# A change to a kernel

A Trainium2 kernel in raw Bass. Each change is traced through the code before it is run; then its result is given, and at the end why.

## The inputs

The reference program's inputs, by name, type and shape:

~~~text
x: float32 [6250, 256]
src: int32 [200000]
dst: int32 [200000]
L0_gnn_W: float32 [256, 256]
L0_gnn_b: float32 [256]
L0_mix_Wqkv: float32 [768, 256]
L0_mix_ln1_g: float32 [256]
L0_mix_ln1_b: float32 [256]
L0_mix_W1: float32 [256, 256]
L0_mix_b1: float32 [256]
L0_mix_W2: float32 [256, 256]
L0_mix_b2: float32 [256]
L0_mix_ln2_g: float32 [256]
L0_mix_ln2_b: float32 [256]
L0_ffn_gate_w: float32 [256, 8]
L0_ffn_gate_b: float32 [8]
L0_ffn_w1: float32 [8, 256, 1024]
L0_ffn_b1: float32 [8, 1024]
L0_ffn_w2: float32 [8, 1024, 256]
L0_ffn_b2: float32 [8, 256]
~~~

## The kernel

This version passes the check below. Parts that the changes do not touch are left out, as marked.

~~~python
from contextlib import ExitStack
import numpy as np
import concourse.bass as bass
from concourse import mybir
from concourse.alu_op_type import AluOpType as ALU
F32 = mybir.dt.float32
F16 = mybir.dt.float16
BF16 = mybir.dt.bfloat16
I32 = mybir.dt.int32
I16 = mybir.dt.int16
ACTF = mybir.ActivationFunctionType
AX = mybir.AxisListType
N = 6250
D = 256
E = 200000
NT = 49
LAST = N - 48 * 128
EP, EC = 125, 1600
NR = 12493
PT = 25
# ... lines 21 to 24 left out
PAIR = 2
N_GATHER = 22
PSUB = (10, 10, 10, 10, 10, 10, 4)
NX, NF, CAP = 8, 1024, 977
RW = 272
ST = 8
SLAST = CAP - 7 * 128
PARTS = ((0, 1, 2, 3), (4,), (5, 6, 7))
# ... lines 33 to 38 stand in the diff
GROUPS = [list(range(4 * g, 4 * g + 4)) for g in range(11)] + [[44, 45, 46], [47, 48]]
ORDER_M = 'gfmohcdb'
VNORM = 2000
EARLY = 8
GCOST = 1.8
ORD = 0
SLACK_W = 1000
MID = 4
IF_TAIL = 1000
EPS = 1e-5
HUGE = 10 ** 6
C_ID, C_TRI, C_BD, C_E977, C_DESC, C_TOK, C_IOTA, C_2G, C_SEL, C_TILE = 0, 128, 256, 388, 396, 404, 453, 581, 606, 608
C_END = 633
class Lines:
    def __init__(self):
        self.times, self.T, self.dma, self.only = {}, None, 0, None
class Line:
    def __init__(self, lines, eng, sem):
        self.lines, self.eng, self.sem, self.n, self.seen, self.t = lines, eng, sem, 0, {}, 0
    def wait(self, w):
# ... lines 59 to 65 left out
        self.t = max(self.t, at(self.lines, w))
        if self.seen.get(sem.num, 0) < v and self.lines.only in (None, self):
            self.eng.wait_ge(sem, v)
            self.seen[sem.num] = v
    def do(self, waits, fn, ns=80):
        self.wait(waits)
        self.n += 1
        self.t += ns
        if self.lines.only in (None, self):
            fn(self.eng).then_inc(self.sem, 1)
        self.lines.times[self.sem.num, self.n] = self.t + 120
        return (self.sem, self.n)
    def raw(self, waits, fn):
        self.wait(waits)
        if self.lines.only in (None, self):
            fn(self.eng)
    def dma(self, waits, fn, lane, ns=60, busy=300):
        self.wait(waits)
        lane.n += 16
        self.t += ns
        if self.lines.only in (None, self):
            fn(self.eng).then_inc(lane.sem, 16)
        if busy is not None:
            self.lines.dma = max(self.t + 1300, self.lines.dma) + busy
        self.lines.times[lane.sem.num, lane.n] = self.lines.dma + 900 if busy is not None else self.t + 3500
        return (lane.sem, lane.n)
# ... lines 92 to 113 left out
def latest(*waits):
    last, rest = {}, list(waits)
# ... lines 116 to 122 left out
def at(lines, w):
    if not w:
        return 0
    if isinstance(w, int):
        return w
    if isinstance(w, list):
        return max(at(lines, v) for v in w)
    return lines.times.get((w[0].num, w[1]), 0)
# ... lines 131 to 133 left out
def run(lines, streams, background=()):
    while any(st.steps for st in streams):
# ... lines 136 to 156 left out
def bcast(ap, shape):
    return ap.to_broadcast(shape)
def build(nc, x, src, dst, gW, gb, wqkvT, ln1g, ln1b, cols, w1T, w2T, b2, ln2g, ln2b,
          gw, gateb, ew1, eb1, ew2, eb2, cst, sel, out):
    es = ExitStack()
    with es:
        def sb(name, shape, dt=F32):
# ... lines 164 to 170 left out
        cd = nc.dram_tensor("cd", (E,), I32).ap()
        buf = nc.dram_tensor("moebuf", (NX * CAP, RW), F32).ap()
        lines = Lines()
        V, A, T, G, S = (Line(lines, e, sem(n)) for e, n in (
            (nc.vector, "vec"), (nc.scalar, "act"), (nc.tensor, "pe"), (nc.gpsimd, "pool"), (nc.sync, "sp")))
        lines.T = T
        CS = sb("cs", [128, C_END])
        idf = CS[:, C_ID:C_ID + 128]
        twog = CS[:, C_2G:C_2G + PT]
# ... lines 180 to 183 left out
        ones32 = sb("ones32", [128, 128])
        onesb = sb("onesb", [65, 128], BF16)
        iotaE = sb("iotaE", [128, 128, 12], F16)
        R1 = sb("r1", [128, 12544])
        R2 = sb("r2", [128, 12544])
        R3 = sb("r3", [128, 12544])
# ... lines 190 to 192 left out
        wq16 = sb("wq16", [128, 2, 2, 768], F16)
        dI = R1[:, 0:EC + 1].bitcast(I32)
        sI = R1[0:EP, 1712:1712 + EC].bitcast(I32)
        cmI = R1[0:EP, 3424:3424 + EC].bitcast(I32)
        cm16 = cmI.bitcast(I16).rearrange("p (c h) -> p c h", h=2)
        unI = R1[:, 11610:11610 + EC // 2].bitcast(F16)
        cmp5 = R1[:, 5136:7636].rearrange("p (t c) -> p t c", t=PT)
        A16 = R1[:, 7800:9400].bitcast(F16).rearrange("p (t c) -> p t c", t=PT)
        T16, T16n, D16 = (R1[:, c:c + 101].bitcast(F16).rearrange("p (h c) -> p h c", h=2) for c in (9400, 9502, 9604))
        scrI = R1[:, 9706:9906].bitcast(I32)
        s1t = R1[0:EP, 9906:9906 + PT]
        hh = R1[:, 9932:9933]
        iota16 = R1[:, 9940:10004].bitcast(F16)
        dif = R1[:, 10010:10010 + EC].bitcast(I32)
        Gt = R1[:, :].bitcast(F16).rearrange("p (j c) -> p j c", j=NT)
        X = R2[:, :].rearrange("p (j c) -> p j c", j=NT)
# ... lines 209 to 218 left out
        U = g4(R2[:, take(1024):o])
# ... lines 220 to 230 left out
        wgf = k2(R3[:, 642:1154])
        wg16 = R3[:, 1154:1666].bitcast(F16).rearrange("p (h k f) -> p h k f", h=2, k=2)
        wqf = k2(R3[:, 1666:3202])
# ... lines 234 to 264 left out
        W = R4[:, 0:128 * PT].bitcast(I32).rearrange("p (t c) -> p t c", t=PT)
# ... lines 266 to 279 left out
        w2 = sb("w2", [128, 2, D])
        gws = sb("gws", [128, 2, NX])
        BD = sb("BD", [128, 2, 132])
        g1r = sb("g1r", [128, D])
        g2r = sb("g2r", [128, D])
        b2r = sb("b2r", [128, D])
        gbr = sb("gbr", [128, D])
# ... lines 287 to 289 left out
        mv = sb("mv", [128, NT, 2])
        st6 = sb("st6", [128, 8, 6])
        tbl = sb("tbl", [128, 10, NT])
        tb = {k: tbl[:, i, :] for i, k in enumerate(("ve", "r", "deg", "dinv", "gs", "dsc", "epv", "t0", "nm", "t1"))}
        nti = sb("nti", [128, NT], I32)
        nti2 = sb("nti2", [128, NT], I32)
        ptb = sb("ptb", [128, 8, PT])
        idx2 = sb("idx2", [128, PT], I32)
        sm = sb("sm", [128, 32])
        srow = sb("srow", [1, 112])
        smi = sb("smi", [1, 50], I32)
        flg = sb("flg", [1, 1], I32)
        cnt = sb("cnt", [1, 8], I32)
        flb = sb("flb", [128, 1])
        scl = sb("scl", [128, 6])
# ... lines 305 to 307 left out
        nb = sb("nb", [128, 3, 4])
        nt4 = sb("nt4", [128, 3, 4])
        nti4 = sb("nti4", [128, 3, 4], I32)
        zd = [sb(f"zd{i}", [128, 8]) for i in range(2)]
        gt = sb("gt", [128, 4, 4, 8])
        gt4 = sb("gt4", [128, 6, 4])
        oh16 = sb("oh16", [128, 4, 8], F16)
# ... lines 315 to 328 stand in the diff
            t = V.do([waits, V.do([waits], lambda e: e.memset(b[:, 0:n], 0.0))], lambda e: e.tensor_copy(h[:, 0:n], f[:, 0:n]), 200)
            for p in (0, 32, 64):
                yield [t]
                t = V.do([t], lambda e: e.tensor_copy(b[p:p + m, 0:n], h[p:p + m, 0:n]), 140)
                if p < 64:
                    yield [t]
                    t = V.do([t], lambda e: e.tensor_tensor(f[:, 0:n], f[:, 0:n], h[:, 0:n], ALU.subtract), 336)
# ... lines 336 to 338 left out
        def nv(n):
            return 70 + int(1.04 * n)
        def nh(n):
            return 70 + int(0.52 * n)
        def na(n, ap=0):
            return 60 + int(0.84 * n) + 93 * ap
        def n4(n):
            return max(110, int(1.68 * n))
        def n1(n):
            return max(27, int(0.42 * n))
        l_c, l_s, l_w, l_wq, l_wg = (lane(n) for n in ("l_c", "l_s", "l_w", "l_wq", "l_wg"))
        l_z = [lane(f"l_z{i}") for i in range(3)]
        l_e, l_e2, l_cd = lane("l_e"), lane("l_e2"), lane("l_cd")
        l_x = [lane(f"l_x{i}") for i in range(7)]
# ... lines 353 to 364 stand in the diff
                t_xl.append(S.dma([], lambda e: e.dma_start(
                    X[:, 8 * i:8 * i + 8, :], x[1024 * i:1024 * (i + 1), :].rearrange("(j p) c -> p j c", p=128)), l_x[i],
                    busy=2900))
# ... lines 368 to 373 stand in the diff
               V.do([], lambda e: e.tensor_copy(tri16[:, :], CS[:, C_TRI:C_TRI + 128])),
               V.do([], lambda e: e.memset(ones16[:, :], 1.0)),
               V.do([], lambda e: e.memset(ones32[:, :], 1.0)),
               V.do([], lambda e: e.memset(onesb[:, :], 1.0)),
               V.do([], lambda e: e.memset(sm[:, :], 0.0)),
               V.do([], lambda e: e.memset(ohs[:, :], 0.0))]
# ... lines 380 to 393 stand in the diff
            load_x0(i)
        t_sel = A.dma([], lambda e: e.dma_start(SEL, sel), l_s, busy=700)
        for dstt, srct in ((w1, w1T), (w2, w2T), (gws, gw)):
            A.dma([], lambda e: e.dma_start(dstt[:, :, :], wk(srct)), l_w)
        A.dma([], lambda e: e.dma_start(colp[:, :, :], cols), l_w)
        for t_, v in ((g1r, ln1g), (g2r, ln2g), (b2r, ln2b), (gbr, gb)):
            A.dma([], lambda e: e.dma_start(t_[:, :], v.partition_broadcast(128)), l_w)
# ... lines 401 to 404 left out
        t_w = A.dma([], lambda e: e.dma_start(eb1s[:, :, :], eb1), l_w, busy=3500)
        tI1, tI2 = scrI[0:EP, 0:100], scrI[0:EP, 100:200]
        d16 = dI[0:EP, 0:EC].rearrange("p (a b) -> p a b", b=16)[:, :, 0]
        V.do([t_d], lambda e: e.tensor_scalar(tI1, d16, 63, None, ALU.bitwise_and))
        t1 = V.do([], lambda e: e.tensor_scalar(tI2, d16, 8128, None, ALU.bitwise_and))
        t3 = V.do([], lambda e: e.tensor_copy(hh[0:EP, :], dI[0:EP, 0:1]))
        V.do([t1], lambda e: e.tensor_copy(T16[0:EP, 1, 0:100], tI1))
        V.do([], lambda e: e.tensor_copy(T16[0:EP, 0, 0:100], tI2))
        t1 = V.do([t3], lambda e: e.tensor_scalar(hh[0:EP, :], hh[0:EP, :], 0.5, None, ALU.mult))
        t1 = V.do([t1], lambda e: e.memset(hh[0:1, :], -1.0))
        V.do([], lambda e: e.memset(T16[0:EP, 0, 100:101], 0.0))
        t2 = V.do([], lambda e: e.tensor_copy(T16[0:EP, 1, 100:101], CS[0:EP, C_TOK:C_TOK + 1]))
        t1 = V.do([t1], lambda e: e.tensor_scalar(s1t, CS[0:EP, C_TILE:C_TILE + PT], -1.0, hh[0:EP, 0:1], ALU.mult, ALU.add))
        t2 = V.do([t2], lambda e: e.tensor_scalar(T16n[0:EP, :, :], T16[0:EP, :, :], -1.0, None, ALU.mult))
        for h in range(2):
            T.do([t2, t_c], lambda e: e.matmul(P[0][0:EP, 101 * h:101 * h + 101], id16[0:EP, 0:EP], T16[0:EP, h, :], start=True, stop=False))
# ... lines 421 to 478 stand in the diff
                for k in range(2):
                    tb1 = T.do([t_w, fp[3]], lambda e: e.matmul(
                        P[3][:, 200 + 4 * fc:201 + 4 * fc], w1[:, k, 128 * fc:128 * fc + 128], colp[:, k, 1:2],
                        start=k == 0, stop=k == 1))
            for fc in range(2):
                fp[3] = V.do([tb1], lambda e: e.tensor_tensor(
                    colp[:, fc, 3:4], P[3][:, 200 + 4 * fc:201 + 4 * fc], colp[:, fc, 2:3], ALU.add))
# ... lines 486 to 489 left out
        dgc = sb("dgc", [128, 4, PT])
        junk = [sb(f"junk{i}", [128, 128], F16) for i in range(4)]
        last_junk = [None] * 4
        ntwog = ptb[:, 0, :]
        t_ng = V.do([t_csl], lambda e: e.tensor_scalar(ntwog, twog, -1.0, -0.5, ALU.mult, ALU.add))
        def counts_stream():
            for t_ in range(PT):
                yield lambda: [ind[t_ // 5]] if t_ // 5 in ind else None
                yield room()
                t = last_junk[t_ % 2] = V.do([ind[t_ // 5], last_junk[t_ % 2]], lambda e: e.tensor_scalar(
                    junk[t_ % 2][:, :], W16[:, t_, :, 1], twog[:, t_:t_ + 1], 0.0, ALU.is_lt, ALU.add, accum_out=dgc[:, 0, t_:t_ + 1]), 265)
                jk = 2 + t_ % 2
                ta = last_junk[jk] = A.do([ind[t_ // 5], last_junk[jk], t_ng], lambda e: e.activation(
                    junk[jk][:, :], W16[:, t_, :, 1], ACTF.Sign, bias=ntwog[:, t_:t_ + 1], accum_out=dgc[:, 1, t_:t_ + 1]), 293)
            flow["cn"] = [t, ta]
            t_cn = V.do([ta], lambda e: e.tensor_scalar(dgc[:, 1, :], dgc[:, 1, :], -0.5, 64.0, ALU.mult, ALU.add))
# ... lines 506 to 512 stand in the diff
                t_uns = T.do([t_un, fp[0]], lambda e: e.matmul(
                    P[0][0:100, 256:257], unI[0:EP, c:c + 100], ones16[0:EP, 0:1], start=c == 0, stop=c + 100 == EC))
            for h in range(2):
                n = PT - h
                o_ = P[0][:, 32 * h:32 * h + n]
                T.do([t, t_sel, fp[0]], lambda e: e.matmul(o_, SEL[:, 128 * h:128 * h + 128], dgc[:, 2, 0:n], start=True, stop=False), 60)
                T.do([t], lambda e: e.matmul(o_, SEL[:, 256 + 128 * h:384 + 128 * h], dgc[:, 3, 0:n], start=False, stop=False), 60)
                T.do([t], lambda e: e.matmul(o_, SEL[:, 258 + 128 * h:386 + 128 * h], ptb[:, 6, 0:n], start=False, stop=h == 0), 60)
                if h:
                    T.do([t], lambda e: e.matmul(o_, SEL[:, 514:642], ptb[:, 6, 1:PT], start=False, stop=True), 60)
            for h in range(2):
                t = T.do([ts_], lambda e: e.matmul(P[0][0:1, 64 + 32 * h:64 + 32 * h + PT], CS[:, C_SEL + h:C_SEL + h + 1],
                                                 ptb[:, 6, :], start=True, stop=True))
            yield [t_cn]
            t_ = V.do([t_cn], lambda e: e.tensor_tensor(ptb[:, 5, :], W16[:, :, 127, 1], twog, ALU.subtract))
            t_ = V.do([t_], lambda e: e.tensor_scalar(ptb[:, 5, :], ptb[:, 5, :], 1.0, None, ALU.is_le))
            t_ = V.do([], lambda e: e.tensor_scalar(ptb[:, 4, :], ptb[:, 2, :], float(NR - 1), None, ALU.is_lt))
            t_ = V.do([t_], lambda e: e.tensor_tensor(ptb[:, 7, :], ptb[:, 5, :], ptb[:, 4, :], ALU.mult))
            t_ = V.do([t_], lambda e: e.tensor_reduce(sm[:, 4:5], ptb[:, 7, :], AX.X, ALU.add))
            yield [t, t_]
            V.do([t], lambda e: e.tensor_copy(sm[0:100, 3:4], P[0][0:100, 256:257]))
            t_ = V.do([(V.sem, V.n)], lambda e: e.tensor_tensor(sm[:, 5:6], sm[:, 4:5], sm[:, 3:4], ALU.add))
            t = T.do([t_], lambda e: e.matmul(P[0][0:1, 128:129], sm[:, 5:6], ones32[:, 0:1], start=True, stop=True))
            yield [t]
            V.do([t], lambda e: e.tensor_scalar(deg[:, 0:NT:2], P[0][:, 0:PT], 1.0, None, ALU.add))
            t_deg = V.do([], lambda e: e.tensor_scalar(deg[:, 1:NT:2], P[0][:, 32:32 + PT - 1], 1.0, None, ALU.add))
            V.do([], lambda e: e.tensor_copy(srow[:, 0:NT:2], P[0][0:1, 64:64 + PT]))
            V.do([], lambda e: e.tensor_copy(srow[:, 1:NT:2], P[0][0:1, 96:96 + PT - 1]))
# ... lines 541 to 547 stand in the diff
            t = V.do([t], lambda e: e.tensor_scalar(srow[:, 107:108], srow[:, 106:107], float(CAP_E), None, ALU.is_gt))
            t = V.do([t], lambda e: e.tensor_tensor(srow[:, 108:109], srow[:, 107:108], srow[:, 110:111], ALU.add))
            t_f = V.do([t], lambda e: e.tensor_scalar(srow[:, 109:110], srow[:, 108:109], 0.0, 20000.0, ALU.is_gt, ALU.mult))
            flow["fl"] = V.do([t_f], lambda e: e.tensor_copy(flg[:, :], srow[:, 109:110]))
            flow["sb"] = V.do([], lambda e: e.tensor_scalar(smi[0:1, 0:NT], srow[:, 0:NT], float(E - CAP_E), None, ALU.min))
# ... lines 553 to 573 stand in the diff
            j = len(x_next)
            return [flow["ln", j // 8], fr] if j < NT and ("ln", j // 8) in flow else None
        def g_gate():
            j = len(g_next)
            return [t_xt[j], flow["gs"]] if j < NT and j in t_xt and "fb" in flow and "wg" in flow else None
        def tile_stream(i):
            bk = (0, 2, 3, 7)[i]
            xb = xnb[i]
            fr = None
            if i == 0:
                yield lambda: [] if "fb" in flow else None
            while len(g_next) < NT:
                yield lambda: [fp[bk], g_gate()] if g_gate() else [fp[bk], x_gate(fr)] if x_gate(fr) else (
                    [] if len(g_next) == NT else None)
                if g_gate():
                    j = len(g_next)
                    g_next.append(j)
                    for k in range(2):
                        for a, b in PASSES:
                            t = T.do([t_xt[j], fp[bk], flow["wg"]], lambda e: e.matmul(
                                P[bk][:, 0:256], xnT[:, j, a, k, :], wg16[:, b, k, :],
                                start=k == 0 and a == 0 and b == 0, stop=k == 1 and a == 1), 107)
                    yield [t]
                    th = A.do([t, flow["gs"], flow["cn"], t_cd], lambda e: e.activation(
                        Gt[:, j, 0:D], P[bk][:, 0:256], ACTF.Copy, scale=tb["gs"][:, j:j + 1]), na(256, 1))
                    yield [th]
                    g_done[j] = fp[bk] = V.do([th], lambda e: e.scalar_tensor_tensor(
                        Gt[:, j, D:2 * D], P[bk][:, 0:256], tb["gs"][:, j:j + 1], Gt[:, j, 0:D], ALU.mult, ALU.subtract), nv(320))
                elif x_gate(fr):
                    j = len(x_next)
                    x_next.append(j)
                    if j < 12:
                        tx = A.do([flow["ln", j // 8], fr], lambda e: e.activation(
                            xb, X[:, j, :], ACTF.Identity, bias=tb["nm"][:, j:j + 1], scale=tb["r"][:, j:j + 1]), na(256, 2))
                    else:
                        tx = G.do([flow["ln", j // 8], fr], lambda e: e.tensor_scalar(
                            xb, X[:, j, :], tb["r"][:, j:j + 1], tb["nm"][:, j:j + 1], ALU.mult, ALU.add), 540)
                    yield [tx, fp[bk]]
                    for k in range(2):
                        fr = T.do([tx, fp[bk]], lambda e: e.transpose(
                            P[bk][:, 128 * k:128 * k + 128], xb[:, 128 * k:128 * k + 128], idf), 109)
                    yield [fr]
                    th = A.do([fr], lambda e: e.activation(
                        xnT[:, j, 0, :, :], k2(P[bk][:, 0:256]), ACTF.Copy, scale=1024.0), na(256))
                    yield [th]
                    t_xt[j] = fp[bk] = V.do([th], lambda e: e.scalar_tensor_tensor(
                        xnT[:, j, 1, :, :], k2(P[bk][:, 0:256]), 1024.0, xnT[:, j, 0, :, :], ALU.mult, ALU.subtract), nv(256))
        def gd_stream():
            for i in range(7):
                js = range(7 * i, 7 * i + 7)
                yield lambda: [g_done[j] for j in js] if all(j in g_done for j in js) else None
                t_gd.append(S.dma([g_done[j] for j in js], lambda e: e.dma_start(
                    gd[896 * i:896 * (i + 1), :].rearrange("(j p) c -> p j c", p=128), Gt[:, 7 * i:7 * i + 7, :]), l_g[i], busy=2550))
            flow["G"] = t_gd[-1]
# ... lines 628 to 639 left out
        def decode_stream():
# ... lines 641 to 646 left out
            for q in range(13):
                ts = range(2 * q, min(2 * q + 2, PT))
                n = len(ts)
                sl = slice(ts[0], ts[-1] + 1)
# ... lines 651 to 660 left out
                tk = V.do([tq, ti], lambda e: e.scalar_tensor_tensor(f2(tK16), f2(tI), 2.0, f2(tQ), ALU.mult, ALU.add), nv(256))
# ... lines 662 to 681 left out
        def kv_stream(i):
# ... lines 683 to 688 left out
            t1 = V.do([], lambda e: e.memset(v1[i][:, :, 128:129], 1.0))
# ... lines 690 to 721 left out
        def q_stream(i):
# ... lines 723 to 729 left out
            while len(q_next) < 26:
# ... lines 731 to 734 left out
                if not (all(j in t_xt for j in tiles) and "wq" in flow and at(lines, fr_q) <= lines.T.t):
# ... lines 736 to 740 left out
                for k in range(2):
                    for a, b in PASSES:
                        tq = T.do([fr_q, flow["wq"], [t_xt[j] for j in tiles]], lambda e: e.matmul(
                            P[bk][:, 0:n].rearrange("p (j n) -> p j n", j=nt), wq16[:, b, k, 128 * fc:128 * fc + 128],
# ... lines 745 to 750 left out
                yield room(A)
                A.do([tq, fr_qe, flow["qi"]], lambda e: e.activation(qE[i][:, 0:n], P[bk][:, 0:n], ACTF.Exp, scale=qi), na(n, 1))
                fr_q = A.do([], lambda e: e.activation(qR[i][:, 0:n], P[bk][:, 0:n], ACTF.Relu, scale=qi), na(n, 1))
                yield [fr_q, fr_qo]
                yield room()
                fr_qe = V.do([fr_q, fr_qo], lambda e: e.scalar_tensor_tensor(
                    qo[i][:, 0:n], qE[i][:, 0:n], 1.0, qR[i][:, 0:n], ALU.min, ALU.add), nv(n))
                fr_qo = S.dma([fr_qe], lambda e: e.dma_start(qd[fc, :, 512 * g:512 * g + n], qo[i][:, 0:n]), l_q, busy=730)
# ... lines 759 to 761 left out
            fp[bk] = fr_q
        def kv_end():
            yield lambda: [fr_kp] if not left["kv"] and not left["q"] and "G" in flow else None
            qi = scl[:, 2:3]
            done = (T.sem, T.n)
            for k in range(2):
                V.do([fr_kp], lambda e: e.tensor_scalar(BD[:, k, 0:128], P[1][:, 129 * k:129 * k + 128], qi, None, ALU.mult))
                tk = V.do([], lambda e: e.tensor_copy(sm[:, 20 + k:21 + k], P[1][:, 129 * k + 128:129 * k + 129]))
            for k in range(2):
                ta = V.do([tk], lambda e: e.tensor_tensor(BD[:, k, 0:128], BD[:, k, 0:128], CS[:, C_BD:C_BD + 128], ALU.mult))
                t = V.do([ta], lambda e: e.tensor_scalar(
                    BD[:, k, 128:132], CS[:, C_BD + 128:C_BD + 132], sm[:, 20 + k:21 + k], None, ALU.mult))
            t_rec = V.do([done], lambda e: e.memset(rec[:, :, :], 0.0))
            flow["kv"] = [t, done, (A.sem, A.n), t_rec]
# ... lines 776 to 782 stand in the diff
        fbank = (0, 2, 4, 5, 6, 7)
        def flat(arr, i):
            return arr[bass.ds(i * EP, EP)].rearrange("(p c) -> p c", c=1)
        def fb_sp(e):
            r = e.value_load(flg[0:1, 0:1])
            with e.If(r > 0):
                start(e)
                with e.Fori(0, EC) as i:
                    e.wait_ge(fb["gosp"], 1)
                    e.sem_clear(fb["gosp"])
                    e.dma_start(fI[1][0:EP, :], flat(dst, i)).then_inc(fb["ds"], 16)
# ... lines 794 to 798 left out
                for q in range(PASS_N):
                    with e.Fori(0, EC) as i:
# ... lines 801 to 803 left out
                        e.dma_start(fI[1][0:EP, :], flat(dst, i)).then_inc(fb["ds"], 16)
            e.end_ifs()
        def fb_pool(e):
            r = e.value_load(flg[0:1, 0:1])
            with e.If(r > 0):
                start(e)
                e.wait_ge(fb["gw"], 1)
                for q in range(PASS_N):
                    with e.Fori(0, EC) as i:
# ... lines 813 to 861 left out
        def fb_vec(e):
            r = e.value_load(flg[0:1, 0:1])
            with e.If(r > 0):
# ... lines 865 to 878 left out
                with e.Fori(0, EC) as _:
# ... lines 880 to 886 left out
                    e.tensor_scalar(fHo[0:EP, 128:177], iotaE[0:EP, 0:NT, 0], fK[1][0:EP, :], None, ALU.is_equal).then_inc(fb["oh"], 1)
# ... lines 888 to 922 left out
                        step(e.tensor_scalar(fT[:, :], half(i), tb["dinv"][:, t:t + 1], 1.0 / 512, ALU.mult, ALU.mult))
# ... lines 924 to 931 left out
        before = [*t_gd, t_iE, (A.sem, A.n), (T.sem, T.n), (V.sem, V.n)]
# ... lines 933 to 946 left out
        slack[0] = SLACK_M
# ... lines 948 to 960 left out
        def take_acc(b, waits, acc):
            acc_ready[b] = V.do([waits, fr_t8[place(b)], flow["t8"]], lambda e: e.scalar_tensor_tensor(
                t8[:, place(b), :], acc, tb["dsc"][:, b:b + 1], gbr[:, :], ALU.mult, ALU.add), nv(320))
            return acc_ready[b]
        def self_loop(b, acc, waits):
            for h in range(2):
                t = T.do([waits, t_fbd], lambda e: e.matmul(
                    acc, id16[:, :], Gt[:, b, D * h:D * h + D], start=h == 0, stop=False), n1(256))
            return t
        def gather_streams():
# ... lines 971 to 1017 left out
            def sums():
# ... lines 1019 to 1023 left out
                for i, (bi, s) in enumerate(subs):
                    b = GB[bi]
                    c0 = sum(SUB[:s])
                    for c in range(0, SUB[s], PAIR):
# ... lines 1028 to 1030 left out
                        for u in range(PAIR):
                            for h in range(2):
                                tm = T.do([t_gat[k], t_oh[i]], lambda e: e.matmul(
# ... lines 1034 to 1047 left out
        def dense_streams():
# ... lines 1049 to 1070 left out
            def first():
# ... lines 1072 to 1074 left out
                for di in range(len(DB)):
# ... lines 1076 to 1078 left out
                    for s in range(len(PSUB)):
                        i = di * len(PSUB) + s
                        for c0 in range(0, PSUB[s], 5):
# ... lines 1082 to 1085 left out
                            for c in range(n):
                                tm = T.do([t_o[i], fr_ps[bk]], lambda e: e.matmul(
# ... lines 1088 to 1096 left out
            def second():
# ... lines 1098 to 1100 left out
                for di in range(len(DB)):
# ... lines 1102 to 1104 left out
                    for j in range(NT):
                        for h in range(2):
                            tm = T.do([t_C[di]], lambda e: e.matmul(
# ... lines 1108 to 1132 left out
        def norm(i, nt, waits, eps_table=None):
            if eps_table is None:
                t = V.do(waits, lambda e: e.tensor_scalar(vb[:, i, 0:nt], mvb[i][:, 0:nt, 1], EPS, None, ALU.add))
            else:
                t = V.do(waits, lambda e: e.tensor_tensor(vb[:, i, 0:nt], mvb[i][:, 0:nt, 1], eps_table, ALU.add))
            t = yield from rsqrt([t], rb[:, i, 0:nt], vb[:, i, 0:nt], nt4[:, i, 0:nt], nti4[:, i, 0:nt])
            return V.do([t], lambda e: e.scalar_tensor_tensor(nb[:, i, 0:nt], mvb[i][:, 0:nt, 0], -1.0, rb[:, i, 0:nt], ALU.mult, ALU.mult))
        def mix_stream():
# ... lines 1141 to 1151 left out
            for g in range(13):
# ... lines 1153 to 1165 left out
                for u, j in enumerate(ts):
# ... lines 1167 to 1177 left out
                    tz = V.do([td, fr_nz[i]], lambda e: e.tensor_tensor(
# ... lines 1179 to 1183 left out
                    tu = V.do([tz, txg, fr_U], lambda e: e.scalar_tensor_tensor(
                        U[:, u, :], xg[gi][:, u, :], mv[:, j, 0:1], nz[i], ALU.subtract, ALU.add), nv(320))
                    fr_nz[i] = tu
                    ta = V.do([tu], lambda e: e.bn_stats(st6[:, u, :], U[:, u, :]), nv(256))
                    ta = V.do([ta], lambda e: e.bn_aggr(mvb[0][:, u, :], st6[:, u, :]))
# ... lines 1189 to 1192 left out
                txs = [A.do([t], lambda e: e.activation(U[:, u, :], U[:, u, :], ACTF.Identity,
                                                        bias=nb[:, 0, u:u + 1], scale=rb[:, 0, u:u + 1]), na(300, 2)) for u in range(nt)]
# ... lines 1195 to 1208 left out
                for fc in range(2):
                    yield lambda: [te, side_next()]
                    si, bank = side_bank()
                    for k in range(2):
                        th = T.do([te, fr_side[si]], lambda e: e.matmul(
# ... lines 1214 to 1218 left out
                for u, j in enumerate(ts):
# ... lines 1220 to 1226 left out
                    tz = V.do([ty, ts1], lambda e: e.tensor_tensor(U[:, u, :], py, s1[:, u, :], ALU.add), nv(256))
                    fr_side[si] = [tz]
                    ta = V.do([tz], lambda e: e.bn_stats(st6[:, u, :], U[:, u, :]), nv(256))
                    ta = V.do([ta], lambda e: e.bn_aggr(mvb[1][:, u, :], st6[:, u, :]))
# ... lines 1231 to 1233 left out
                txs = [A.do([t], lambda e: e.activation(s1[:, u, :], U[:, u, :], ACTF.Identity,
                                                        bias=nb[:, 1, u:u + 1], scale=rb[:, 1, u:u + 1]), na(300, 2)) for u in range(nt)]
                fr_U = txs[-1]
                yield [txs[-1]]
                tm = V.do([txs[-1]], lambda e: e.tensor_tensor(
                    s1[:, 0:nt, :], s1[:, 0:nt, :], bcast(g2r[:, :].unsqueeze(1), [128, nt, D]), ALU.mult), nv(256 * nt))
                tm = V.do([tm], lambda e: e.tensor_tensor(
# ... lines 1241 to 1244 left out
        def finish_stream():
# ... lines 1246 to 1253 left out
            for g in range(13):
# ... lines 1255 to 1262 left out
                tx = V.do([xg_ready[g], [acc_ready[j] for j in ts], fr_rec], lambda e: e.scalar_tensor_tensor(
# ... lines 1264 to 1267 left out
                for u in range(nt):
                    ta = V.do([tx], lambda e: e.bn_stats(st6[:, u, :], rc[:, u, 0:256]), nv(256))
                    ta = V.do([ta], lambda e: e.bn_aggr(mvb[2][:, u, :], st6[:, u, :]))
# ... lines 1271 to 1326 left out
                ta = V.do([], lambda e: e.tensor_reduce(gt[:, 3, 0, :], oh16[:, 0:nt, :].rearrange("p t x -> p x t"), AX.X, ALU.add))
# ... lines 1328 to 1347 left out
        WA = [[half16(R1, 4096 * i + 1024 * h, 2048, 2) for h in range(2)] for i in range(3)]
# ... lines 1349 to 1353 left out
        HF = [R3[:, 8192 + 512 * i:8704 + 512 * i] for i in range(3)] + [R4[:, 2176:2688]]
# ... lines 1355 to 1363 left out
        MX = R3[:, 12304:12310]
        SC = [R3[:, 12312 + 24 * i:12336 + 24 * i] for i in range(3)]
        B1 = [R3[:, 12384 + 8 * i:12392 + 8 * i] for i in range(3)]
        HT = [R2[:, 4 * CAP * h:4 * CAP * (h + 1)].bitcast(F16).rearrange("p (f n) -> p f n", f=8) for h in range(2)]
# ... lines 1368 to 1405 left out
        def prep_x(x_, tiles):
# ... lines 1407 to 1409 left out
            for v in range(len(tiles) + 2):
# ... lines 1411 to 1427 left out
                pv = P[pb][:, 0:256].rearrange("p (k n) -> p k n", k=2)[:, :, 0:n]
# ... lines 1429 to 1448 left out
        def prep_w():
# ... lines 1450 to 1458 left out
            tm = V.do([free0], lambda e: e.tensor_tensor(b2of, CS[0:72, C_ID:C_ID + 8], CS[0:72, C_ID + 32:C_ID + 40], ALU.add))
            flow["b2of"] = V.do([tm], lambda e: e.tensor_tensor(b2of, b2of, CS[0:72, C_ID + 64:C_ID + 72], ALU.add))
            for x_ in range(NX):
# ... lines 1462 to 1465 left out
                for q, st, key in ((0, SA, "a"), (1, SB, "b")):
                    for h in range(2):
# ... lines 1468 to 1470 left out
                        sq[h] = A.do([w[key], fw["MX"][0], fw["WA"][i], sq[h]], lambda e: e.activation(
                            WA[i][0][:, h, :].rearrange("p (a c) -> p a c", a=kk), st[:, kk * h:kk * h + kk, :], ACTF.Square,
                            accum_out=MX[:, 3 * h + q:3 * h + q + 1]), na(1024))
# ... lines 1474 to 1530 left out
        def expert(x_, p):
# ... lines 1532 to 1574 left out
            for s in tiles:
# ... lines 1576 to 1592 left out
                def send(waits, n, ii, i4, s, f_):
                    fw["EW"][ii] = V.do(waits, lambda e: e.copy_predicated(
# ... lines 1595 to 1601 left out
            if p:
                G.raw([(l_opt.sem, l_opt.n)], lambda e: e.dma_reset(range(l_opt.sem.num, l_opt.sem.num + 1)))
                G.raw([], lambda e: e.sem_clear(l_opt.sem))
# ... lines 1605 to 1641 left out
        run(lines, [s for k in ORDER_M for s in order[k]], [weights, rows2])
        free1.extend([(T.sem, T.n), (V.sem, V.n), (A.sem, A.n), (G.sem, G.n), tok_out, tok_sc])
# ... lines 1644 to 1647 left out
        slack[0] = SLACK_E
# ... lines 1649 to 1678 left out
        wqkvT=np.ascontiguousarray(a["L0_mix_Wqkv"].T), ln1g=a["L0_mix_ln1_g"], ln1b=a["L0_mix_ln1_b"],
# ... lines 1680 to 1699 left out
~~~

## The check

Each version is built for the chip and then run in the instruction-level simulator with its race detector on. The run must end, and the outputs must be finite and agree with the reference within bounds. A version can fail by a data race, a semaphore race, a deadlock, NaN or inf, wrong values, a read of memory that it has not written, or a refusal by the build. The simulator fills memory that was never written with NaN and refuses most reads of bytes that still belong to an earlier tile.

## Change 1, to the kernel above

~~~diff
--- before.py
+++ after.py
@@ -33,6 +33,7 @@
 PASS_T = 12
 PASS_N = -(-NT // PASS_T)
 SLACK = 2000
+SLACK_S = 300
 SLACK_M = 4000
 SLACK_E = 4000
 VLEAD = -1000
@@ -315,14 +316,25 @@
         ohs = sb("ohs", [128, 8], F16)
         slot = [sb(f"slot{i}", [128, 4], I32) for i in range(2)]
         P = [es.enter_context(nc.psum_tensor(f"ps{i}", [128, 512], F32)) for i in range(8)]
+        fillers = [[], []]
+        def fill():
+            for q in fillers:
+                if q and at(lines, q[0][0]) <= V.t + 60:
+                    q.pop(0)[1]()
+                    return
         def rsqrt(waits, y, v, a, yi):
             t = V.do(waits, lambda e: e.tensor_scalar(yi, v.bitcast(I32), 1, None, ALU.arith_shift_right))
+            fill()
             yield [t]
             t = V.do([t], lambda e: e.tensor_scalar(y.bitcast(I32), yi, -1.0, float(0x5f3759df), ALU.mult, ALU.add))
             for _ in range(3):
+                fill()
                 t = V.do([t], lambda e: e.tensor_tensor(a, y, y, ALU.mult))
+                fill()
                 t = V.do([t], lambda e: e.scalar_tensor_tensor(a, a, -0.5, v, ALU.mult, ALU.mult))
+                fill()
                 t = V.do([t], lambda e: e.scalar_tensor_tensor(y, a, 1.5, y, ALU.add, ALU.mult))
+            fill()
             yield [t]
             return t
         def split_rows(waits, f, h, b, n, m=1):
@@ -353,12 +365,10 @@
         wk = lambda v: v.rearrange("(k p) f -> p k f", p=128)
         t_dz = G.do([], lambda e: e.memset(dI[:, EC:EC + 1], HUGE))
         t_x0 = V.do([], lambda e: e.memset(X[:, 48, :], 0.0), nv(256))
-        S.dma([t_dz], lambda e: e.dma_start(dI[0:EP - 1, :], bass.AP(dst.tensor, 0, [[EC, EP - 1], [1, EC + 1]])), l_e)
-        t_d = S.dma([], lambda e: e.dma_start(dI[EP - 1:EP, 0:EC], dst[(EP - 1) * EC:E].rearrange("(p c) -> p c", p=1)), l_e, busy=2400)
+        S.dma([t_dz], lambda e: e.dma_start(dI[EP - 1:EP, 0:EC], dst[(EP - 1) * EC:E].rearrange("(p c) -> p c", p=1)), l_e, busy=20)
+        t_d = S.dma([], lambda e: e.dma_start(dI[0:EP - 1, :], bass.AP(dst.tensor, 0, [[EC, EP - 1], [1, EC + 1]])), l_e, busy=2200)
         t_csl = A.dma([], lambda e: e.dma_start(CS[:, :], cst), l_c)
         t_s = A.dma([], lambda e: e.dma_start(sI, src.rearrange("(p c) -> p c", p=EP)), l_e2, busy=2200)
-        t_wg = A.dma([], lambda e: e.dma_start(wgf, wk(gW)), l_wg, busy=700)
-        t_wq = A.dma([], lambda e: e.dma_start(wqf, wk(wqkvT)), l_wq, busy=2200)
         t_xl = []
         def load_x0(i):
             if i < 6:
@@ -368,6 +378,8 @@
             else:
                 t_xl.append(S.dma([t_x0], lambda e: e.dma_start(X[0:LAST, 48, :], x[6144:N, :]), l_x[6]))
         load_x0(0)
+        t_wq = A.dma([], lambda e: e.dma_start(wqf, wk(wqkvT)), l_wq, busy=2200)
+        t_wg = A.dma([], lambda e: e.dma_start(wgf, wk(gW)), l_wg, busy=700)
         V.do([], lambda e: e.memset(id16s[:, 0:2], 0.0))
         t_c = [V.do([t_csl], lambda e: e.tensor_copy(id16[:, :], idf)),
                V.do([], lambda e: e.tensor_copy(iota16, CS[:, C_IOTA:C_IOTA + 128])),
@@ -380,14 +392,13 @@
         t_zr = G.do([], lambda e: e.memset(zrow[:, :], 0.0))
         t_zr = G.do([t_zr], lambda e: e.memset(zrow[:, 258:259].bitcast(I32), HUGE))
         t_rz = V.do([], lambda e: e.memset(R6[0:65, 0:520], 0.0), 500)
-        t_iE = G.do([t_csl], lambda e: e.tensor_copy(iotaE[:, :, :], bcast(CS[:, C_IOTA:C_IOTA + 128].unsqueeze(2), [128, 128, 12])), 5200)
         flow, ind, t_xt = {}, {}, {}
         t_gd = []
         fp = [None] * 8
-        tcc = [G.do([t_d], lambda e: e.tensor_copy(cm16[:, :, 1], dI[0:EP, 0:EC]), 1500),
+        tcc = [G.do([t_d], lambda e: e.tensor_copy(cm16[:, :, 1], dI[0:EP, 0:EC]), 5460),
                A.do([t_s], lambda e: e.activation(cm16[:, :, 0], sI, ACTF.Copy), na(EC))]
         t_cd = S.dma([tcc], lambda e: e.dma_start(cd.rearrange("(p c) -> p c", p=EP), cmI), l_cd, busy=2200)
-        t_dif = G.do([t_d], lambda e: e.tensor_tensor(dif[0:EP, :], dI[0:EP, 0:EC], dI[0:EP, 1:EC + 1], ALU.subtract), 3500)
+        t_iE = G.do([t_csl], lambda e: e.tensor_copy(iotaE[:, :, :], bcast(CS[:, C_IOTA:C_IOTA + 128].unsqueeze(2), [128, 128, 12])), 5200)
         load_x0(1)
         for i in range(2, 7):
             S.wait(t_xl[i - 2])
@@ -421,58 +432,83 @@
             t2 = T.do([], lambda e: e.matmul(P[0][0:EP, 101 * h:101 * h + 101], sh16[0:EP, 0:EP], T16n[0:EP, h, :], start=False, stop=True))
         fp[0] = t_df = V.do([t2], lambda e: e.tensor_copy(D16[0:EP, :, :], P[0][0:EP, 0:202].rearrange("p (h c) -> p h c", h=2)))
         sbank = (0, 2, 3, 7, 5)
-        for q in range(5):
-            for t_ in range(5 * q, 5 * q + 5):
-                ta = V.do([t1], lambda e: e.tensor_scalar(A16[0:EP, t_, :], iota16[0:EP, :], s1t[:, t_:t_ + 1], None, ALU.is_gt), 93)
-                for h in range(2):
-                    tm = T.do([ta, t_df], lambda e: e.matmul(
-                        P[sbank[q]][:, 101 * (t_ % 5):101 * (t_ % 5) + 101], A16[0:EP, t_, :], D16[0:EP, h, :], start=h == 0, stop=h == 1), 45)
-            fp[sbank[q]] = tm
-        for q in range(5):
-            sl, bk = slice(5 * q, 5 * q + 5), sbank[q]
-            pv = P[bk][:, 0:505].rearrange("p (t c) -> p t c", t=5)
-            tc = V.do([fp[bk]], lambda e: e.tensor_tensor(
-                cmp5[:, sl, :], pv[:, :, 0:100], bcast(twog[:, sl].unsqueeze(2), [128, 5, 100]), ALU.is_lt), nv(500))
-            fp[bk] = t = V.do([], lambda e: e.tensor_scalar(ptb[:, 4, sl], pv[:, :, 100], 100.0, None, ALU.mult))
-        tc = V.do([tc], lambda e: e.tensor_reduce(ptb[:, 2, :], cmp5, AX.X, ALU.add), nv(2500))
-        tc = V.do([tc], lambda e: e.tensor_scalar(ptb[:, 3, :], ptb[:, 2, :], 1.0, 0.0, ALU.subtract, ALU.max))
-        tc = V.do([tc], lambda e: e.tensor_tensor(ptb[:, 4, :], ptb[:, 4, :], ptb[:, 3, :], ALU.add))
-        tc = V.do([tc], lambda e: e.tensor_scalar(ptb[:, 2, :], ptb[:, 4, :], float(NR - 1), 0.0, ALU.min, ALU.max))
-        tc = V.do([tc], lambda e: e.tensor_copy(idx2[:, :], ptb[:, 2, :]))
         l_wn = [lane(f"l_wn{i}") for i in range(5)]
-        for t_ in range(PT):
-            ind[t_ // 5] = G.dma([tc, t_cd], lambda e: e.indirect_dma_start(
-                W[:, t_, :], None, cd.rearrange("(a b) -> a b", b=16),
-                bass.IndirectOffsetOnAxis(ap=idx2[:, t_:t_ + 1], axis=0)), l_wn[t_ // 5], 1040, None)
-        def spread(waits, mx, k, bk, c, tmp, res):
-            t = T.do([waits, fp[bk]], lambda e: e.matmul(P[bk][0:k, c:c + 128], mx, idf, start=True, stop=True), 214)
-            t = V.do([t], lambda e: e.tensor_reduce(tmp[0:k, 0:1], P[bk][0:k, c:c + 128], AX.X, ALU.max), nv(128))
-            t = V.do([t], lambda e: e.tensor_scalar(tmp[0:k, 1:1 + k], CS[0:k, C_ID:C_ID + k], tmp[0:k, 0:1], None, ALU.mult))
-            t = T.do([t], lambda e: e.matmul(P[bk][:, c:c + k], ones32[0:k, :], tmp[0:k, 1:1 + k], start=True, stop=True))
-            fp[bk] = V.do([t], lambda e: e.tensor_copy(res, P[bk][:, c:c + k]))
-            return fp[bk]
+        def starts_of(t_):
+            bk = sbank[t_ // 5]
+            ta = V.do([t1], lambda e: e.tensor_scalar(A16[0:EP, t_, :], iota16[0:EP, :], s1t[:, t_:t_ + 1], None, ALU.is_gt), 164)
+            for h in range(2):
+                fp[bk] = T.do([ta, t_df], lambda e: e.matmul(
+                    P[bk][:, 101 * (t_ % 5):101 * (t_ % 5) + 101], A16[0:EP, t_, :], D16[0:EP, h, :], start=h == 0, stop=h == 1), 80)
+        def search_stream():
+            fillers[0].extend(([t1], lambda t_=t_: starts_of(t_)) for t_ in range(PT))
+            while fillers[0]:
+                yield lambda: V.t - SLACK_S
+                fill()
+            flow["found"] = True
+            for q in range(5):
+                sl, bk = slice(5 * q, 5 * q + 5), sbank[q]
+                pv = P[bk][:, 0:505].rearrange("p (t c) -> p t c", t=5)
+                yield lambda: V.t - SLACK_S
+                tc = V.do([fp[bk]], lambda e: e.tensor_tensor(
+                    cmp5[:, sl, :], pv[:, :, 0:100], bcast(twog[:, sl].unsqueeze(2), [128, 5, 100]), ALU.is_lt), nv(500))
+                fp[bk] = V.do([], lambda e: e.tensor_scalar(ptb[:, 4, sl], pv[:, :, 100], 100.0, None, ALU.mult))
+            yield lambda: V.t - SLACK_S
+            tc = V.do([tc], lambda e: e.tensor_reduce(ptb[:, 2, :], cmp5, AX.X, ALU.add), nv(2500))
+            fill()
+            tc = V.do([tc], lambda e: e.tensor_scalar(ptb[:, 3, :], ptb[:, 2, :], 1.0, 0.0, ALU.subtract, ALU.max))
+            tc = V.do([tc], lambda e: e.tensor_tensor(ptb[:, 4, :], ptb[:, 4, :], ptb[:, 3, :], ALU.add))
+            tc = V.do([tc], lambda e: e.tensor_scalar(ptb[:, 2, :], ptb[:, 4, :], float(NR - 1), 0.0, ALU.min, ALU.max))
+            tc = V.do([tc], lambda e: e.tensor_copy(idx2[:, :], ptb[:, 2, :]))
+            for t_ in range(PT):
+                ind[t_ // 5] = G.dma([tc, t_cd], lambda e: e.indirect_dma_start(
+                    W[:, t_, :], None, cd.rearrange("(a b) -> a b", b=16),
+                    bass.IndirectOffsetOnAxis(ap=idx2[:, t_:t_ + 1], axis=0)), l_wn[t_ // 5], 1040, None)
+            flow["dif"] = G.do([t_d], lambda e: e.tensor_tensor(dif[0:EP, :], dI[0:EP, 0:EC], dI[0:EP, 1:EC + 1], ALU.subtract), 3500)
+            slack[0] = SLACK
+            flow["wn"] = True
         PASSES = ((0, 0), (0, 1), (1, 0))
-        slack = [SLACK]
+        slack = [SLACK_S]
+        scr = [R3[:, c:c + 256] for c in (4866, 5122, 5378)]
+        fr_scr = [None] * 3
+        def scratch():
+            fr_scr.append(fr_scr.pop(0))
+            scr.append(scr.pop(0))
+            return fr_scr[-1]
         def room(q=V):
             return lambda: q.t - slack[0]
         def operands_stream():
-            yield [t_wg, t_wq]
-            yield room()
-            V.do([t_wg], lambda e: e.tensor_reduce(sm[:, 6:7], wgf, AX.XY, ALU.max, apply_absolute_value=True), nv(512))
-            t = V.do([t_wq], lambda e: e.tensor_reduce(sm[:, 7:8], wqf, AX.XY, ALU.max, apply_absolute_value=True), nv(1536))
+            t = None
+            for c, (tw, w) in enumerate(((t_wg, wgf), (t_wq, wqf))):
+                yield [tw]
+                yield room(A)
+                t = A.do([tw, t_c, t, *fr_scr], lambda e: e.activation(
+                    (R3[:, 4866:5122], R3[:, 4866:5634])[c].bitcast(BF16).rearrange("p (k f) -> p k f", k=2), w, ACTF.Square, accum_out=sm[:, 6 + c:7 + c]), na(w.shape[1] * w.shape[2]))
+                fr_scr[:] = [t] * 3
             yield [t]
-            t = spread([t], sm[:, 6:8], 2, 1, 0, sm[:, 8:11], sm[:, 12:14])
-            t = V.do([t], lambda e: e.tensor_scalar(sm[:, 12:14], sm[:, 12:14], 1e-18, 1e18, ALU.max, ALU.min))
-            t = V.do([t], lambda e: e.tensor_scalar(scl[:, 0:2].bitcast(I32), sm[:, 12:14].bitcast(I32), 0x7f800000, None, ALU.bitwise_and))
+            t = V.do([t], lambda e: e.tensor_scalar(sm[:, 6:8], sm[:, 6:8], 1e34, None, ALU.min))
+            yield [t]
+            t = T.do([t, fp[1]], lambda e: e.matmul(P[1][:, 0:2], ones32[:, :], sm[:, 6:8], start=True, stop=True), 110)
+            yield [t]
+            t = fp[1] = V.do([t], lambda e: e.tensor_scalar(scl[:, 0:2], P[1][:, 0:2], 1e-36, 1e36, ALU.max, ALU.min))
+            fill()
+            t = V.do([t], lambda e: e.tensor_scalar(
+                scl[:, 0:2].bitcast(I32), scl[:, 0:2].bitcast(I32), 24, 23, ALU.arith_shift_right, ALU.logical_shift_left))
+            fill()
+            t = V.do([t], lambda e: e.tensor_scalar(scl[:, 0:2].bitcast(I32), scl[:, 0:2].bitcast(I32), float(64 << 23), None, ALU.add))
+            fill()
             t_sw = V.do([t], lambda e: e.tensor_scalar(scl[:, 4:6].bitcast(I32), scl[:, 0:2].bitcast(I32), -1.0, float(268 << 23), ALU.mult, ALU.add))
-            V.do([], lambda e: e.tensor_scalar(scl[:, 3:4].bitcast(I32), scl[:, 0:1].bitcast(I32), float(-6 * 2 ** 23), None, ALU.add))
+            V.do([], lambda e: e.tensor_scalar(scl[:, 3:4].bitcast(I32), scl[:, 0:1].bitcast(I32), float(-10 * 2 ** 23), None, ALU.add))
             flow["qi"] = V.do([], lambda e: e.tensor_scalar(scl[:, 2:3].bitcast(I32), scl[:, 1:2].bitcast(I32), float(-24 * 2 ** 23), None, ALU.add))
-            yield room()
-            th = A.do([t_sw], lambda e: e.activation(wq16[:, 0, :, :], wqf, ACTF.Copy, scale=scl[:, 5:6]), na(1536, 1))
-            th = G.do([th], lambda e: e.tensor_scalar(wqf, wqf, scl[:, 5:6], 0.0, ALU.mult, ALU.add), 1600)
-            flow["wq"] = G.do([th], lambda e: e.tensor_tensor(wq16[:, 1, :, :], wqf, wq16[:, 0, :, :], ALU.subtract), 3300)
+            t = []
+            for k in range(2):
+                yield room(A)
+                th = A.do([t_sw], lambda e: e.activation(wq16[:, 0, k, :], wqf[:, k, :], ACTF.Copy, scale=scl[:, 5:6]), na(768, 1))
+                t.append(V.do([th], lambda e: e.scalar_tensor_tensor(wq16[:, 1, k, :], wqf[:, k, :], scl[:, 5:6], wq16[:, 0, k, :], ALU.mult, ALU.subtract), nv(768)))
+            flow["wq"] = t
+            yield lambda: [] if "wn" in flow else None
             yield room()
             th = A.do([t_sw], lambda e: e.activation(wg16[:, 0, :, :], wgf, ACTF.Copy, scale=scl[:, 4:5]), na(512, 1))
+            yield [th]
             flow["wg"] = V.do([th], lambda e: e.scalar_tensor_tensor(wg16[:, 1, :, :], wgf, scl[:, 4:5], wg16[:, 0, :, :], ALU.mult, ALU.subtract), nv(560))
         def mix_weights():
             for fc in range(2):
@@ -506,7 +542,7 @@
             deg = tb["deg"]
             ts_ = V.do([t_cn], lambda e: e.scalar_tensor_tensor(ptb[:, 6, :], ptb[:, 2, :], 16.0, dgc[:, 0, :], ALU.mult, ALU.add))
             t = V.do([t_cn], lambda e: e.tensor_tensor(dgc[:, 2, :], dgc[:, 1, :], dgc[:, 0, :], ALU.subtract))
-            t_un = A.do([t_dif], lambda e: e.activation(unI[0:EP, :], dif[0:EP, :], ACTF.Relu), na(EC))
+            t_un = A.do([flow["dif"]], lambda e: e.activation(unI[0:EP, :], dif[0:EP, :], ACTF.Relu), na(EC))
             t = V.do([ts_, t], lambda e: e.scalar_tensor_tensor(dgc[:, 3, :], ptb[:, 6, :], -1.0, dgc[:, 2, :], ALU.mult, ALU.subtract))
             yield [t_un, t, fp[0]]
             for c in range(0, EC, 100):
@@ -541,7 +577,7 @@
             V.do([], lambda e: e.memset(srow[:, NT:NT + 1], float(E)))
             fp[0] = t_v0 = V.do([], lambda e: e.tensor_copy(srow[:, 110:111], P[0][0:1, 128:129]))
             t_dinv = yield from rsqrt([t_deg], tb["dinv"], deg, tb["t0"], nti[:, :])
-            flow["gs"] = V.do([t_dinv], lambda e: e.tensor_scalar(tb["gs"], tb["dinv"], 2.0 ** -18, None, ALU.mult))
+            flow["gs"] = V.do([t_dinv], lambda e: e.tensor_scalar(tb["gs"], tb["dinv"], 2.0 ** -14, None, ALU.mult))
             flow["dsc"] = V.do([flow["qi"]], lambda e: e.tensor_scalar(tb["dsc"], tb["dinv"], scl[:, 3:4], None, ALU.mult))
             t = V.do([t_v0], lambda e: e.tensor_tensor(srow[:, 56:56 + NT], srow[:, 1:NT + 1], srow[:, 0:NT], ALU.subtract))
             t = V.do([t], lambda e: e.tensor_reduce(srow[:, 106:107], srow[:, 56:56 + NT], AX.X, ALU.max))
@@ -553,21 +589,48 @@
             yield [t_f]
             t_m3 = T.do([t_f, fp[0]], lambda e: e.matmul(P[0][:, 404:405], ones32[0:1, :], srow[:, 109:110], start=True, stop=True))
             flow["fb"] = fp[0] = V.do([t_m3], lambda e: e.tensor_copy(flb[:, :], P[0][:, 404:405]))
+        def stats(j):
+            fr_st[j % 8] = V.do([t_xl[j // 8], t_x0, fr_st[j % 8]], lambda e: e.bn_stats(st6[:, j % 8, :], X[:, j, :]), nv(256))
+        fr_st = [None] * 8
         def ln_stream():
+            yield [t_xl[0]]
+            sl = slice(0, 8)
+            ta = None
+            for j in range(8):
+                yield room(A)
+                ta = A.do([t_xl[0], scratch(), t_c], lambda e: e.activation(scr[-1], X[:, j, :], ACTF.Copy, accum_out=tb["t1"][:, j:j + 1]), na(256))
+                fr_scr[-1] = ta
+            yield [ta]
+            t = V.do([ta], lambda e: e.tensor_scalar(tb["nm"][:, sl], tb["t1"][:, sl], -1.0 / D, None, ALU.mult))
+            yield [t]
+            for j in range(8):
+                yield room(A)
+                ta = A.do([t, scratch()], lambda e: e.activation(
+                    scr[-1], X[:, j, :], ACTF.Square, bias=tb["nm"][:, j:j + 1], accum_out=mv[:, j, 1:2]), na(256, 1))
+                fr_scr[-1] = ta
+            yield [ta]
+            t = V.do([ta], lambda e: e.tensor_scalar(tb["ve"][:, sl], mv[:, sl, 1], 1.0 / D, EPS, ALU.mult, ALU.add))
             for i in range(7):
-                js = range(8 * i, min(8 * i + 8, NT))
-                sl = slice(js[0], js[-1] + 1)
-                yield [t_xl[i]]
-                for j in js:
-                    yield room()
-                    ta = V.do([t_xl[i], t_x0], lambda e: e.bn_stats(st6[:, j % 8, :], X[:, j, :]), nv(256))
-                for j in js:
-                    t = V.do([ta], lambda e: e.bn_aggr(mv[:, j, :], st6[:, j % 8, :]))
-                t = V.do([t], lambda e: e.tensor_scalar(tb["ve"][:, sl], mv[:, sl, 1], EPS, None, ALU.add))
+                if i:
+                    yield [t_xl[i]]
+                    while fillers[1]:
+                        yield room()
+                        fillers[1].pop(0)[1]()
+                    for j in js:
+                        t = V.do([fr_st[j % 8]], lambda e: e.bn_aggr(mv[:, j, :], st6[:, j % 8, :]))
+                        fr_st[j % 8] = t
+                    t = V.do([t], lambda e: e.tensor_scalar(tb["ve"][:, sl], mv[:, sl, 1], EPS, None, ALU.add))
+                if i < 6:
+                    js = range(8 * i + 8, min(8 * i + 16, NT))
+                    fillers[1].extend(([t_xl[j // 8]], lambda j=j: stats(j)) for j in js)
                 t = yield from rsqrt([t], tb["r"][:, sl], tb["ve"][:, sl], tb["t1"][:, sl], nti2[:, sl])
                 V.do([t], lambda e: e.tensor_scalar(tb["epv"][:, sl], tb["ve"][:, sl], EPS, None, ALU.mult))
-                t = V.do([], lambda e: e.scalar_tensor_tensor(tb["nm"][:, sl], mv[:, sl, 0], -1.0, tb["r"][:, sl], ALU.mult, ALU.mult))
+                if i:
+                    t = V.do([], lambda e: e.scalar_tensor_tensor(tb["nm"][:, sl], mv[:, sl, 0], -1.0, tb["r"][:, sl], ALU.mult, ALU.mult))
+                else:
+                    t = V.do([ta], lambda e: e.tensor_tensor(tb["nm"][:, sl], tb["nm"][:, sl], tb["r"][:, sl], ALU.mult))
                 flow["ln", i] = t
+                sl = slice(js[0], js[-1] + 1)
         l_g = [lane(f"l_g{i}") for i in range(7)]
         g_done, x_next, g_next = {}, [], []
         def x_gate(fr):
@@ -776,7 +839,7 @@
         background = [Stream(s) for s in (
             decode_stream(), *(kv_stream(i) for i in range(3)), *(q_stream(i) for i in range(4)), zeros_stream(), kv_end())]
         run(lines, [Stream(s) for s in (
-            operands_stream(), counts_stream(), gd_stream(), ln_stream(), *(tile_stream(i) for i in range(4)))], background)
+            search_stream(), operands_stream(), counts_stream(), gd_stream(), ln_stream(), *(tile_stream(i) for i in range(4)))], background)
         t_fl, t_sb = flow["fl"], flow["sb"]
         deg = tb["deg"]
         fb = {n: sem("fb_" + n) for n in ("ix", "ds", "gosp", "gopl", "gat", "gdn", "oh", "pe", "pin", "pout", "v", "hd", "gd", "gw", "done")}
~~~

### Trace

1. The hunks in order.
   - New constant `SLACK_S`.
   - New `fillers` and `fill()`, called inside `rsqrt`.
   - The two dst DMAs on `l_e` swap. The wg and wq loads move behind `load_x0(0)`.
   - `t_iE` and `t_dif` move on the Pool queue.
   - The search becomes `search_stream` (banks 0, 2, 3, 7, 5), and `spread` goes.
   - Weight scales come from a sum of squares through `scr` in R3 4866:5634, `sm[:, 6:8]` and `P[1]`.
   - `scl[:, 3:4]` goes from -6 to -10, and `gs` from 2^-18 to 2^-14.
   - `t_dif` becomes `flow["dif"]`.
   - `ln_stream` computes group 0 on ScalarE and leaves groups 1 to 6 on `bn_stats`.
   - `search_stream` joins the run.

2. dst DMAs: can the second overwrite column EC before the HUGE memset? The first carries `[t_dz]`, and that wait sits on the same SP queue ahead of the second. `t_d` is the lane count 32, which needs both transfers in full. This closes.

3. Pool order: `flow["dif"]` reads `dI` (R1 0:1601), and `Gt[:, 0, :]` later overwrites R1 0:256. The Gt write waits `flow["gs"]`. That comes through `t_deg`, the matmul of `sm[:, 5:6]`, the copy of `P[0][0:100, 256:257]`, `t_un` and `flow["dif"]`. So the Pool read finishes first. `counts` reads `flow["dif"]` only after `ind` entries exist. The stream makes those and the dif entry between two yields, so no KeyError is met.

4. Weight scales: are shapes and producers right? At c=0, 256 words give 512 bf16 as [2, 256], which matches `wgf`. At c=1, 768 words give 1536 as [2, 768], which matches `wqf`. `accum_out` is fp32 in `sm`, whose memset is in `t_c`, and ScalarE waits on `t_c`. The second Square waits on the first through `t`. The matmul's `ones32` memset is earlier on VectorE than the waited count. Other users of R3 4866:5634 lie in left-out lines, so that overlap cannot be settled.

5. Numbers: with S = 2^(2k), bits >> 24 gives (127+2k)>>1 = 63+k. Shifted left by 23 and with 64<<23 added, the exponent is 127+k. The added values are multiples of 2^23, exact in fp32. The weight scale is 268-(127+k) = 141-k, that is 2^(14-k). Any weight is below 2^(k+1), so it stays under 2^15 in fp16. For `Gt`: 2^10 from xnT, 2^14 from weights and 2^-14 from `gs` leave 2^10, and `dsc` carries 2^-10. With a normalized row of norm at most 16, |Gt| stays under 2^15. The scaling closes. The fallback's constants are partly left out.

6. Search banks: can tile_stream take bank 2 while `starts_of` still fills it? `flow["found"]` is written, but no printed line reads it. Streams 1 to 3 begin once `("ln", 0)` exists. `starts_of` waits `[ta, t_df]` and, for bank 2, not a reader of its bank. Only the planned times keep them apart.
   - The search starts near 8 us by the planned times, then 25 × 164 ns = 4.1 us and five compares of about 590 ns.
   - Group 0 needs its x load at about 10 us, then 8 × 275 and 8 × 368 ns on ScalarE, then `rsqrt`.
   - The search therefore ends first by the model, and `fp[bk]` then names the VectorE read. This is possible trouble, not certain.

7. `fill()`: does it disturb slots of `st6`? `stats(j)` waits `fr_st[j % 8]`. In `ln_stream` i=0, `js` = 8..15 is queued before `rsqrt`. At i=1 the leftovers are drained and `bn_aggr` reads each slot with its own wait. At i=5 `js` is 48..48, and at i=6 one `bn_aggr` runs with `sl` = 48:49. Lambdas bind `j=j`. Besides `t_x0` and `fr_st`, which come from earlier VectorE operations, the waits of `stats` are x loads, which do not depend on these VectorE operations, so no cycle arises here.

8. Group 0 of `ln_stream`: which names does it write? The removed line `bn_aggr(mv[:, j, :], st6[:, j % 8, :])` wrote both mean and variance for j=0..7. The replacement writes:
   - the row sum to `tb["t1"][:, j:j+1]`;
   - `-1/D` times it to `tb["nm"][:, 0:8]`;
   - the sum of squares by `accum_out=mv[:, j, 1:2]`;
   - `tb["ve"]` from `mv[:, sl, 1]` times `1.0 / D`.

   `nm` is then multiplied by `r`. Column 0 of `mv` gets no write. Queued `stats` start at `8 * i + 8`, hence j=8 for i=0, so `bn_aggr` first covers j=8..15, then through 48.

9. Does a later reader need `mv[:, 0:8, 0]`? `ln_stream` avoids it at i=0 by its `else` branch. The printed line in `mix_stream` does not: `xg[gi][:, u, :], mv[:, j, 0:1], nz[i], ALU.subtract, ALU.add`. There `for u, j in enumerate(ts)` goes over the tiles of g = 0..12; `GROUPS[0]` is 0..3 and `GROUPS[1]` is 4..7, so j=0 reads `mv[:, 0, 0:1]` as a per-partition scalar. `mv` is its own tensor, `sb("mv", [128, NT, 2])`, not a view of a reused region. No printed line other than `bn_aggr` and the new `accum_out` writes it. Lines 1141 to 1151 and others are left out, but the earlier version needed no second writer of the means.

10. Consequence: the per-partition scalar for j=0 is unwritten memory. `U[:, 0, :]` becomes NaN, `bn_stats` takes it, and rows of tiles 0 to 7 carry it toward the output. The waits do not matter: with no producer, every schedule meets this. A middle trip, j=24, reads a mean from `bn_aggr`, and the last, j=48, does too.

11. Ranking: the bank overlap of step 6 depends on planned times and looks avoided; the R3 overlap cannot be seen. The unwritten mean is certain on the printed lines and should be met at the first such `scalar_tensor_tensor` in `mix_stream`. The forecast is a read of memory never written, with NaN as its visible effect.

Verdict before the run: it reads memory that it has not written, or goes out of bounds (chance of passing: 8 in 100).

### Result

The version read memory that it had not written, or went out of bounds.

~~~text
RuntimeError: Attempt to read data for sbuf tensor mv (id: 31) accessed memory that's uninitialized
~~~

## Trying a fix

Steps 8 to 10 found it: the message names `mv`, whose column 0 has no writer for tiles 0 to 7, while `mix_stream` reads `mv[:, j, 0:1]`. A repair has to store `tb["t1"]` times `1.0 / D` there before `rsqrt` reuses that row sum as scratch.

~~~diff
--- before.py
+++ after.py
@@ -602,4 +602,5 @@
                 fr_scr[-1] = ta
             yield [ta]
+            V.do([ta], lambda e: e.tensor_scalar(mv[:, sl, 0], tb["t1"][:, sl], 1.0 / D, None, ALU.mult))
             t = V.do([ta], lambda e: e.tensor_scalar(tb["nm"][:, sl], tb["t1"][:, sl], -1.0 / D, None, ALU.mult))
             yield [t]
~~~

Column 0 gets the positive mean for tiles 0 to 7. The write waits for the row sums, and the `nm` operation after it gives the count that the squares wait for, so neither they nor the scratch writes of `rsqrt` can race it. One more VectorE operation shifts the planned times slightly. The bank order, which rests on planned times, and the R3 scratch in left-out lines could still hide a second fault, but a pass is likely. Chance of passing: 82 in 100.

The patched version passed the check.

The run confirms that a written `mv[:, 0:8, 0]` clears the refusal and that outputs stay within the bounds; the patched version was not run on a chip. The patch cures the fault: it stores the true mean and keeps group 0 on ScalarE, at the price of one small VectorE operation. Placed behind the `nm` operation, but ahead of `rsqrt`, it would serve as well. The try was too strict in saying that a repair has to use `tb["t1"]` before `rsqrt`: `tb["nm"][:, sl]` holds the negative mean until it is multiplied by `r`, so its negation would also give the mean. The bank order and R3 scratch are not proven.

## Why change 1 failed

The rule comes from the check: bytes never written may not be read as the per-partition scalar of a `scalar_tensor_tensor`, as here. Before the change `bn_aggr(mv[:, j, :], st6[:, j % 8, :])` filled both columns for every tile, so any later reader found a mean.

On a chip the scalar would be leftover bytes. `U` is normalized afterwards, which cancels a finite row offset of moderate size; NaN or huge leftovers would spoil the rows. Lines between are left out, so harm is unclear.

The trace in hindsight. Steps 8 and 9 decided it: the removed writer of column 0, then the surviving reader in `mix_stream`. The run of the patched version bears the cause out.

The visible effect named in steps 10 and 11 was not seen: the run stopped with an error at the read, so no NaN spread through `U`.

Step 4 left the R3 4866:5634 overlap on left-out lines, and step 6 rested on planned times for the banks. The patched version keeps both pieces of code unchanged and passes the check, so neither failed there; nothing about a chip follows.

To carry over. When an instruction that writes several fields is replaced for all or part of its range, as `bn_aggr` was for group 0, list every field that it wrote there. Then search the later code, such as `mix_stream`, for readers of each field, and see that each one still has a writer.
